# A change to a kernel

A Trainium2 kernel in raw Bass. Each change is traced through the code before it is run; then its result is given, and at the end why.

## The inputs

From the reference program:

~~~python
kernel_name = 'mk_conv_preact_d2_conv_nchw256_r2_3f93f1'
~~~

The reference program's inputs, by name, type and shape:

~~~text
x: float32 [2, 128, 32, 32]
L0_conv_Wq: float32 [8, 16, 16]
L0_conv_bq: float32 [8, 16]
L0_conv_Wk: float32 [8, 16, 16]
L0_conv_bk: float32 [8, 16]
L0_conv_Wv: float32 [8, 16, 16]
L0_conv_bv: float32 [8, 16]
L0_conv_Wp: float32 [8, 16, 16]
L0_conv_bp: float32 [8, 16]
L1_conv_conv_w: float32 [128, 1, 7, 7]
L1_conv_conv_b: float32 [128]
L1_conv_ln_g: float32 [128]
L1_conv_ln_b: float32 [128]
L1_conv_w1: float32 [128, 512]
L1_conv_b1: float32 [512]
L1_conv_w2: float32 [512, 128]
L1_conv_b2: float32 [128]
~~~

## The kernel

This version passes the check below. Parts that the changes do not touch are left out, as marked.

~~~python
from contextlib import ExitStack
import concourse.bass as bass
from concourse import mybir
F32 = mybir.dt.float32
BF16 = mybir.dt.bfloat16
F32R = mybir.dt.float32r
ACT = mybir.ActivationFunctionType
ALU = mybir.AluOpType
AX = mybir.AxisListType
P = 128
B = 2
HEADS, D = 8, 16
SIDE = 32
N = SIDE * SIDE
T = B * HEADS
NT = N // P
HALF = N // 2
PARTS = 2
TERMS = 3
STACK = TERMS * D
ROWS = STACK + PARTS
MAXIMA, VALUES = 64, 0
CELLS = 3
Q_ORDER = (0, 0, 1)
K_ORDER = (0, 1, 0)
SCALE = float(D) ** -0.5
VW = 32
PR = 4
KS = 7
PAD = KS // 2
WIDE = SIDE + 2 * PAD
PADDED = WIDE * WIDE
SHIFTS = 4
CG = P // SHIFTS
GROUPS = P // CG
SPAN = 2
TAPS = GROUPS * KS * SPAN
HID = 4 * P
FC = HID // P
PE_RUNS = (7, 10)
DVE_TAPS = (12, 14)
PE_TAPS = tuple(n // SPAN * KS + n % SPAN * SHIFTS for n in PE_RUNS)
PE_ROWS = tuple(-(-n // SPAN) for n in PE_RUNS)
POOL_TAPS = KS * KS - PE_TAPS[0] - DVE_TAPS[0]
PIECES = ((0, 0, N), (1, 0, HALF), (1, HALF, N))
OUTPUTS = PIECES[:-1] + ((1, HALF, HALF + N // 4), (1, HALF + N // 4, N))
SPLIT = tuple(max(SIDE // 2, SIDE // 2 + n - 1 - PAD) for n in PE_ROWS)
TOP = tuple(n + PAD for n in SPLIT)
GN_EPS = 1e-5
LN_EPS = 1e-6
(C_GROUP, C_WQ, C_WK) = range(0, 3 * P, P)
(V_BQ, V_BK, V_BP, V_CB, V_G, V_B, V_B2, V_B1) = range(3 * P, 3 * P + 8)
C_SOON = V_B1 + FC
(C_WV, C_WP, C_ID, C_CENTRE, C_MEAN, C_ONES, C_MASK) = range(C_SOON, C_SOON + 7 * P, P)
C_TAPS = C_MASK + CG
C_CONV = C_TAPS + TAPS
C_END = C_CONV + KS * KS
SUMS_INSIDE = 2 * (2 * KS - 2)
AHEAD = 2 * NT - 3
LATER = 2
UT_AT = 128
GN_AT = 384
TURN_AT = 4
BANKS = (4, 5, 7)
FINISH = {(HEADS, 6): ("oc", 0), (HEADS + 1, 0): ("oc", 1), (HEADS + 1, 2): ("proj", 0), (HEADS + 1, 6): ("proj", 1),
          (T - 2, 4): ("mean",), (T - 2, 6): ("var",)}
def uses_of_banks():
    uses = []
    for n in range(T * NT):
        t, j = divmod(n, NT)
        uses += [("half", n, c) for c in range(2)]
        if j == TURN_AT:
            uses.append(("turn", t))
        if (t, j) in FINISH:
            uses.append(FINISH[t, j])
    return uses
def cell_of(t):
    return t % CELLS * N
def build(nc, x, wpack, bvrow, ones3, w1, w2, out):
    pad_dram = nc.dram_tensor("pad_dram", (P, PADDED + SHIFTS), F32, kind="Internal").ap()
    uses = uses_of_banks()
    bank_of = {use: BANKS[n % len(BANKS)] for n, use in enumerate(uses)}
    previous = {use: uses[n - len(BANKS)] for n, use in enumerate(uses) if n >= len(BANKS)}
    with ExitStack() as ctx:
        def sb(name, shape, dt=F32):
            return ctx.enter_context(nc.sbuf_tensor(name, shape, dt))
        def sem(name):
            return ctx.enter_context(nc.semaphore(name))
        xs = sb("xs", [P, B, N])
        xn = sb("xn", [P, B, N])
        w = sb("w", [P, C_END])
        bv = sb("bv", [P, 1])
        bout = sb("bout", [P, 1])
        hl = sb("hl", [P, B, 2, PARTS, N], F32R)
        qs = sb("qs", [P, CELLS * N], F32R)
        ks = sb("ks", [P, CELLS * N], F32R)
        minus = sb("minus", [PARTS, N])
        yc2 = sb("yc2", [P, B, N])
        diag = sb("diag", [P, N])
        va = sb("va", [P, T * NT * VW])
        pr = sb("pr", [P, PR, N])
        mx = sb("mx", [P, 2, NT])
        mparts = sb("mparts", [P, 2, PARTS * NT], F32R)
        mrows = sb("mrows", [PARTS * NT, 2, P], F32R)
        u = sb("u", [P, 2, 2 * P])
        us = sb("us", [P, 2, 2 * P])
        rden = sb("rden", [P, 2, 4, 2])
        ot = sb("ot", [P, NT, T * D])
        rowsums = sb("rowsums", [P, SIDE, KS])
        inside = sb("inside", [P, N])
        nshift = sb("nshift", [P, B])
        oc = sb("oc", [P, B, N])
        x1 = xs
        xpad = sb("xpad", [P, PADDED + SHIFTS])
        xr = sb("xr", [P, GROUPS, PADDED + SHIFTS])
        wt = sb("wt", [P, TAPS, CG])
        gn_tiles = [[sb(f"gn{k}_{n}", [P, m]) for n, m in (("stats", 12), ("chan", 2), ("dev", 1), ("spread", 1),
                                                           ("vareps", 1), ("rstd", 1), ("mean", 1))]
                    for k in range(2 * B)]
        variance = sb("variance", [P, len(PIECES), N // 4])
        vareps = sb("vareps", [P, len(PIECES), NT])
        rstd = sb("rstd", [P, len(PIECES), NT])
        zeros = sb("zeros", [P, NT])
        power = sb("power", [P, NT])
        loaded = sb("loaded", [P, 1])
        warm = sb("warm", [P, HALF], BF16)
        b1s = sb("b1s", [P, FC])
        w1s = sb("w1s", [P, HID])
        w1g = sb("w1g", [P, HID])
        w2s = sb("w2s", [P, FC, P])
        ps = ctx.enter_context(nc.psum_tensor("ps", [P, 8, HALF], F32))
        sm = [ps[:, 2 * i:2 * i + 2, :].rearrange("p a n -> p (a n)") for i in range(2)]
        st = [ps[:, b, :] for b in (4, 5)]
        pv = ps[:, 6, :]
        mi = ps[:, 7, :]
        def bank(*use):
            return ps[:, bank_of[use], :]
        def mt_of(s):
            return (bank("turn", s - 1) if s else mi)[0:PARTS * NT, 0:P]
        def ut_of(t):
            return (bank("turn", t + 1) if t + 1 < T else mi)[:, UT_AT:UT_AT + 2 * P]
        def otp_of(t):
            return (us[:, t % 2, :] if t < T - 2 else ut_of(t)).rearrange("p (k q v) -> p q k v", q=4, v=VW)
        halves = [hl[:, b, :, :, :].rearrange("p i r n -> p (i r n)").bitcast(F32) for b in range(B)]
        spare = halves[1]
        acc = [spare[:, b * N:(b + 1) * N] for b in range(B)]
        acc_pool = halves[0][:, 0:N]
        product = halves[0][:, N:2 * N]
        y = [xn[:, b, :] for b in range(B)]
        yc = [yc2[:, b, :] for b in range(B)]
        sq = y
        yn = yc2
        hid = [halves[0].rearrange("p (f n) -> p f n", f=FC), pr]
        fin = [oc[:, b, :] for b in range(B)]
        lower = ps[:, 4:6, :].rearrange("p a n -> p (a n)")
        upper = ps[:, 6:8, :].rearrange("p a n -> p (a n)")
        projected = [sm, [upper, lower]]
        conv_out = sm[0]
        centred = sm[1]
        mlp_out = lower
        lnb = mi[:, GN_AT + 4 * B + 1:GN_AT + 4 * B + 1 + FC]
        def var_out(k):
            return sm[0][:, 0:quarter(k)] if k == 0 else pv[:, P * k:P * k + quarter(k)]
        def scale_out(k):
            return sm[0] if k == 0 else mi
        def quarter(k):
            return (PIECES[k][2] - PIECES[k][1]) // 4
        def tiles(k):
            return (PIECES[k][2] - PIECES[k][1]) // P
        def var_turned(k):
            return sm[0][:, HALF:HALF + NT] if k == 0 else pv[:, 3 * P + NT * k:3 * P + NT * k + tiles(k)]
        out_v = pv[:, 0:2 * P]
        ident = w[:, C_ID:C_ID + P]
        centre = w[:, C_CENTRE:C_CENTRE + P]
        group = w[:, C_GROUP:C_GROUP + P]
        ones = w[:, C_ONES:C_ONES + P]
        def vec(c, n=1):
            return w[:, c:c + n]
        def image(tile):
            return tile.rearrange("p (a c) -> p a c", c=SIDE)
        def window(k, tap):
            _, lo, hi = PIECES[k]
            dy, dx = tap // KS, tap % KS
            return xpad[:, 0:PADDED].rearrange("p (a c) -> p a c", c=WIDE)[
                :, lo // SIDE + dy:hi // SIDE + dy, dx:dx + SIDE]
        def weight(tap):
            return w[:, C_CONV + tap:C_CONV + tap + 1]
        made = {}
        def S(name, b=None):
            full = name if b is None else f"{name}_{b}"
            if full not in made:
                made[full] = sem(full)
            return made[full]
        s_ready = sem("s_ready")
        max_done = sem("max_done")
        m_step = sem("m_step")
        mt_ready = sem("mt_ready")
        mt_done = sem("mt_done")
        s_mrow = [sem(f"s_mrow{r}") for r in range(2)]
        st_ready = sem("st_ready")
        exp_done = sem("exp_done")
        pv_done = sem("pv_done")
        u_ready = sem("u_ready")
        us_ready = sem("us_ready")
        ot_ready = sem("ot_ready")
        rd_ready = sem("rd_ready")
        ot_done = sem("ot_done")
        block = ctx.enter_context(nc.Block())
        def gn_out(n, k):
            where = bank(("mean", "var")[k]) if n == B else mi
            return where[:, GN_AT + 2 * n + k:GN_AT + 2 * n + k + 1]
        def gn_half(v, n, c, source, *arrived):
            v.wait_ge(*arrived)
            nc.vector.bn_stats(gn_tiles[n][0][:, 6 * c:6 * c + 6],
                               source[:, c * HALF:(c + 1) * HALF]).then_inc(S("gn_stats"), 1)
        def gn_aggregate(v, n):
            v.wait_ge(S("gn_stats"), 2 * n + 2)
            nc.vector.bn_aggr(gn_tiles[n][1][:, :], gn_tiles[n][0][:, :]).then_inc(S("gn_chan"), 1)
        def gn_spread(v, n):
            _, chan, dev, spread, _, _, mean = gn_tiles[n]
            v.wait_ge(S("gn_mean"), n + 1)
            v.wait_ge(S("gn_chan"), n + 1)
            nc.vector.tensor_copy(mean[:, :], gn_out(n, 0)).then_inc(S("gn_mean2"), 1)
            v.wait_ge(S("gn_mean2"), n + 1)
            nc.vector.tensor_tensor(dev[:, :], chan[:, 0:1], mean[:, :], ALU.subtract).then_inc(S("gn_dev"), 1)
            v.wait_ge(S("gn_dev"), n + 1)
            nc.vector.scalar_tensor_tensor(out=spread[:, :], in0=dev[:, :], scalar=dev[:, 0:1], in1=chan[:, 1:2],
                                           op0=ALU.mult, op1=ALU.add).then_inc(S("gn_spread"), 1)
        def gn_vareps(v, n):
            v.wait_ge(S("gn_var"), n + 1)
            nc.vector.tensor_scalar(gn_tiles[n][4][:, :], gn_out(n, 1), GN_EPS, None, ALU.add)\
                .then_inc(S("gn_ve"), 1)
        def gn_shift(v, n):
            rs, mean = gn_tiles[n][5:7]
            v.wait_ge(S("gn_rstd"), n + 1)
            nc.vector.tensor_scalar(nshift[:, n - B:n - B + 1], mean[:, 0:1], rs[:, 0:1], -1.0, ALU.mult, ALU.mult)\
                .then_inc(S("gn_shift"), 1)
        def gn_apply(v, n, source, dest, done):
            rs, mean = gn_tiles[n][5:7]
            v.wait_ge(S("gn_rstd"), n + 1)
            nc.vector.tensor_scalar(dest, source, mean[:, 0:1], rs[:, 0:1],
                                    ALU.subtract, ALU.mult).then_inc(done, 1)
        def gn_pe_mean(t, n):
            t.wait_ge(S("gn_chan"), n + 1)
            nc.tensor.matmul(gn_out(n, 0), group, gn_tiles[n][1][:, 0:1], start=True, stop=True)\
                .then_inc(S("gn_mean"), 1)
        def gn_pe_var(t, n):
            t.wait_ge(S("gn_spread"), n + 1)
            nc.tensor.matmul(gn_out(n, 1), group, gn_tiles[n][3][:, :], start=True, stop=True)\
                .then_inc(S("gn_var"), 1)
        def gn_pool(g, n):
            ve, rs = gn_tiles[n][4:6]
            g.wait_ge(S("gn_ve"), n + 1)
            nc.gpsimd.tensor_tensor(rs[:, :], ve[:, :], power[:, 0:1], ALU.pow).then_inc(S("gn_rstd"), 1)
        def stack(queue, i, t, n, blocks=range(TERMS)):
            order, dst = ((Q_ORDER, qs), (K_ORDER, ks))[i]
            queue.wait_ge(S(f"part{i}{n}", t // HEADS), 2 - t // HEADS)
            h = t % HEADS
            for g in blocks:
                if order[g] == n:
                    queue.dma_start(
                        dst[MAXIMA + g * D:MAXIMA + (g + 1) * D, cell_of(t):cell_of(t) + N].bitcast(F32),
                        hl[h * D:(h + 1) * D, t // HEADS, i, n, :].bitcast(F32)).then_inc(S("stack", t), 16)
        def whole_stack(queue, t):
            for n in range(PARTS):
                for i in range(2):
                    stack(queue, i, t, n)
        def second_stack(queue, t):
            queue.wait_ge(S("stack", t), 16 * 2 * TERMS)
            cols = slice(cell_of(t), cell_of(t) + N)
            for side in (qs, ks):
                queue.dma_start(side[VALUES:VALUES + STACK, cols].bitcast(F32),
                                side[MAXIMA:MAXIMA + STACK, cols].bitcast(F32)).then_inc(S("second", t), 16)
        inner = xpad[:, 0:PADDED].rearrange("p (a c) -> p a c", c=WIDE)[:, PAD:PAD + SIDE, PAD:PAD + SIDE]
        def x1_rows(b, lo, hi):
            return (image(x1[:, 0, :]) if b == 0 else inner)[:, lo // SIDE:hi // SIDE, :]
        def ends(b, h):
            return ((0, TOP[b] * WIDE), (TOP[b] * WIDE, (SIDE + PE_ROWS[b] - 1) * WIDE))[h]
        def fill_directly(queue, h, shifts):
            lo, hi = ends(1, h)
            queue.wait_ge(S("xpad", 1), h + 1)
            for half in range(2):
                queue.wait_ge(S(f"conv{half}", 0), 1)
            for s in shifts:
                for g in range(GROUPS):
                    queue.dma_start(xr[s * CG:(s + 1) * CG, g, lo:hi], xpad[g * CG:(g + 1) * CG, lo + s:hi + s])\
                        .then_inc(S(f"rep{h}", 1), 16)
# ... lines 288 to 310 left out
            def row_max(s):
                sp.wait_ge(mt_done, s + 1)
                sp.dma_start(qs[VALUES + STACK:VALUES + ROWS, cell_of(s):cell_of(s) + N].bitcast(F32)
                             .rearrange("r (i p) -> r i p", p=P),
                             mrows[:, s % 2, :].bitcast(F32)).then_inc(s_mrow[s % 2], 16)
            def next_stacks(t):
                if t + 2 < T:
                    sp.wait_ge(s_ready, NT * t)
                    whole_stack(sp, t + 2)
                if t >= 2:
                    sp.wait_ge(st_ready, 2 * NT * (t - 1))
                second_stack(sp, t + 1)
            def send_pad(b, h):
                lo, hi = ends(b, h)
                sp.wait_ge(S("xpad", b), h + 1)
                sp.dma_start(pad_dram[:, lo + h * (SHIFTS - 1):hi + SHIFTS - 1],
                             xpad[:, lo + h * (SHIFTS - 1):hi + SHIFTS - 1]).then_inc(S(f"pad_sent{h}", b), 16)
            def fill(b, h):
                lo, hi = ends(b, h)
                sp.wait_ge(S(f"pad_sent{h}", b), 16)
                for s in range(SHIFTS):
                    sp.dma_start(xr[s * CG:(s + 1) * CG, :, lo:hi],
                                 pad_dram[:, lo + s:hi + s].rearrange("(g c) n -> c g n", c=CG))\
                        .then_inc(S(f"rep{h}", b), 16)
# ... lines 335 to 353 left out
        def _(g):
            nc.gpsimd.memset(power[:, :], -0.5).then_inc(S("power"), 1)
            nc.gpsimd.memset(zeros[:, :], 0.0).then_inc(S("power"), 1)
            nc.gpsimd.memset(warm[:, :], 0.0).then_inc(S("warm"), 1)
            nc.gpsimd.memset(va[:, :], 0.0).then_inc(S("va0"), 1)
            g.wait_ge(S("va0"), 1)
            nc.gpsimd.memset(va[:, :].rearrange("p (t v) -> p t v", v=VW)[:, :, D:D + 1], 1.0).then_inc(S("va0"), 1)
            nc.gpsimd.memset(minus[:, :], -1.0).then_inc(S("minus"), 1)
            g.wait_ge(S("power"), 2)
            gn_pool(g, 0)
            gn_pool(g, 1)
            g.wait_ge(S("w"), 16)
            def split_max(s):
                r = s % 2
                if s >= 2:
                    g.wait_ge(mt_ready, s - 1)
                g.wait_ge(max_done, NT * s + NT)
                high, low = (mparts[:, r, n * NT:(n + 1) * NT] for n in range(PARTS))
                nc.gpsimd.tensor_copy(high, mx[:, r, :]).then_inc(m_step, 1)
                g.wait_ge(m_step, 2 * s + 1)
                nc.gpsimd.tensor_tensor(low, mx[:, r, :], high, ALU.subtract).then_inc(m_step, 1)
            def low_part(i):
                g.wait_ge(S(f"part{i}0", 1), 1)
                g.wait_ge(S(f"copied{i}"), 1)
                nc.gpsimd.tensor_tensor(hl[:, 1, i, 1, :], hl[:, 1, i, 1, :].bitcast(F32), hl[:, 1, i, 0, :].bitcast(F32),
                                        ALU.subtract).then_inc(S(f"part{i}1", 1), 1)
            split_max(0)
            for i in range(2):
                low_part(i)
            split_max(1)
            nc.gpsimd.memset(xpad[:, :], 0.0).then_inc(S("xpad0"), 1)
            nc.gpsimd.tensor_tensor(
                wt[:, :, :], w[:, C_TAPS:C_CONV].rearrange("p (m a) -> p m a", a=1).broadcast_to([P, TAPS, CG]),
                w[:, C_MASK:C_MASK + CG].rearrange("p (a c) -> p a c", a=1).broadcast_to([P, TAPS, CG]),
                ALU.mult).then_inc(S("wt"), 1)
            g.wait_ge(S("w1"), 16)
            nc.gpsimd.tensor_scalar(w1g[:, :], w1s[:, :], vec(V_G), 0.0, ALU.mult, ALU.add).then_inc(S("w1g"), 1)
            def added(out, a, b):
                n = steps[0]
                if n:
                    g.wait_ge(S("inside"), n)
                else:
                    g.wait_ge(S("w"), 16)
                if b is None:
                    nc.gpsimd.tensor_scalar(out, a, 1.0, 0.0, ALU.mult, ALU.add).then_inc(S("inside"), 1)
                else:
                    nc.gpsimd.tensor_tensor(out, a, b, ALU.add).then_inc(S("inside"), 1)
                steps[0] += 1
            def sums_inside(line, tap, spread, middle):
                added(line(0), tap(PAD), tap(PAD + 1))
                for d in range(PAD + 2, KS):
                    added(line(0), line(0), tap(d))
                for i in range(PAD):
                    added(line(i + 1), line(i), tap(PAD - 1 - i))
                added(spread, middle, None)
                added(line(SIDE - 1), tap(0), tap(1))
                for d in range(2, PAD + 1):
                    added(line(SIDE - 1), line(SIDE - 1), tap(d))
                for i in range(PAD - 1):
                    added(line(SIDE - 2 - i), line(SIDE - 1 - i), tap(PAD + 1 + i))
            steps = [0]
            def rows_inside():
                sums_inside(lambda a: rowsums[:, a, :], lambda d: w[:, C_CONV + d * KS:C_CONV + (d + 1) * KS],
                            rowsums[:, PAD + 1:SIDE - PAD, :],
                            rowsums[:, PAD:PAD + 1, :].broadcast_to([P, SIDE - 2 * PAD - 1, KS]))
            def taps_inside():
                sums_inside(lambda c: image(inside)[:, :, c], lambda d: rowsums[:, :, d],
                            image(inside)[:, :, PAD + 1:SIDE - PAD],
                            image(inside)[:, :, PAD:PAD + 1].broadcast_to([P, SIDE, SIDE - 2 * PAD - 1]))
            def pad_image():
                g.wait_ge(S("xpad0"), 1)
                g.wait_ge(S("projected"), 2)
                nc.gpsimd.tensor_tensor(inner, image(xs[:, 0, :]), image(oc[:, 0, :]), ALU.add).then_inc(S("xpad", 0), 2)
                g.wait_ge(S("xpad", 0), 2)
                nc.gpsimd.tensor_copy(image(x1[:, 0, :]), inner).then_inc(S("x1", 0), 1)
            def conv_taps(lo, hi):
                for k in range(lo, hi):
                    tap = PE_TAPS[0] + DVE_TAPS[0] + k
                    if k == 0:
                        g.wait_ge(S("xpad", 0), 2)
                        nc.gpsimd.tensor_scalar(image(acc_pool), window(0, tap), weight(tap), 0.0, ALU.mult, ALU.add)\
                            .then_inc(S("pool_tap"), 1)
                    else:
                        g.wait_ge(S("pool_tap"), k)
                        nc.gpsimd.tensor_scalar(image(product), window(0, tap), weight(tap), 0.0, ALU.mult, ALU.add)\
                            .then_inc(S("pool_product"), 1)
                        g.wait_ge(S("pool_product"), k)
                        nc.gpsimd.tensor_tensor(acc_pool, acc_pool, product, ALU.add).then_inc(S("pool_tap"), 1)
            def ln_pow(k):
                g.wait_ge(S("ln_ve"), k + 1)
                nc.gpsimd.tensor_tensor(rstd[:, k, 0:tiles(k)], vareps[:, k, 0:tiles(k)], power[:, 0:tiles(k)],
                                        ALU.pow).then_inc(S("ln_rstd"), 1)
            split_max(2)
            rows_inside()
            split_max(3)
            taps_inside()
            for s in range(4, HEADS + 4):
                split_max(s)
            pad_image()
            g.wait_ge(S("stack", HEADS - 1), 16 * 2 * TERMS)
            conv_taps(0, 2)
            split_max(T - 4)
            conv_taps(2, 5)
            split_max(T - 3)
            conv_taps(5, 8)
            split_max(T - 2)
            conv_taps(8, 11)
            split_max(T - 1)
            conv_taps(11, POOL_TAPS)
            gn_pool(g, B)
            ln_pow(0)
            gn_pool(g, B + 1)
            ln_pow(1)
            ln_pow(2)
        @block.scalar
        def _(a):
            a.wait_ge(S("power"), 2)
            nc.scalar.activation(loaded[:, :], zeros[:, 0:1], ACT.Exp).then_inc(S("loaded"), 1)
            a.wait_ge(S("w_soon"), 16)
            a.wait_ge(S("va0"), 2)
            def values(b):
                a.wait_ge(S("projv", b), 1)
                for c in range(2):
                    for j in range(4):
                        last = nc.scalar.activation(
                            va[:, :].rearrange("p (t j v) -> p j t v", j=NT, v=VW)
                            [:, 4 * c + j, b * HEADS:(b + 1) * HEADS, 0:D],
                            st[c][:, j * P:(j + 1) * P].rearrange("p (h d) -> p h d", d=D), ACT.Copy)
                last.then_inc(S("va", b), 1)
            def copy_max(s):
                a.wait_ge(mt_ready, s + 1)
                if s >= 2:
                    a.wait_ge(s_mrow[s % 2], 16 * (s // 2))
                nc.scalar.activation(mrows[:, s % 2, :], mt_of(s), ACT.Copy).then_inc(mt_done, 1)
            for i in range(2):
                for c in range(2):
                    a.wait_ge(S(f"proj{i}", 0), c + 1)
                    cols = slice(c * HALF, (c + 1) * HALF)
                    nc.scalar.activation(hl[:, 0, i, 0, cols], sm[i][:, cols], ACT.Identity, bias=vec(V_BQ + i))\
                        .then_inc(S(f"part{i}0", 0), 1)
            stack(nc.scalar, 1, 0, 0, (0,))
            values(0)
            for i in range(2):
                a.wait_ge(S(f"proj{i}", 1), 2)
                nc.scalar.activation(hl[:, 1, i, 0, :], projected[1][i], ACT.Identity, bias=vec(V_BQ + i))\
                    .then_inc(S(f"part{i}0", 1), 1)
                nc.scalar.activation(hl[:, 1, i, 1, :].bitcast(F32), projected[1][i], ACT.Identity, bias=vec(V_BQ + i))\
                    .then_inc(S(f"copied{i}"), 1)
            copy_max(0)
            values(1)
            def copy_u(t):
                a.wait_ge(pv_done, NT * t + NT)
                if t >= 2:
                    a.wait_ge(ot_ready, t - 1)
                nc.scalar.activation(u[:, t % 2, :], out_v, ACT.Copy).then_inc(u_ready, 1)
            def head(t, also={}):
                for j in range(NT):
                    n = NT * t + j
                    for c in range(2):
                        a.wait_ge(st_ready, 2 * n + c + 1)
                        if c == 0 and n >= PR:
                            a.wait_ge(pv_done, n - PR + 1)
                        nc.scalar.activation(pr[:, n % PR, c * HALF:(c + 1) * HALF], bank("half", n, c), ACT.Exp,
                                             scale=SCALE).then_inc(exp_done, 1)
                    if j == LATER - 1 and t:
                        copy_u(t - 1)
                    if j == TURN_AT and t + 1 < T:
                        copy_max(t + 1)
                        if t:
                            copy_turned(t - 1)
                    if j in also:
                        also[j]()
            def copy_turned(t):
                if t >= 2:
                    a.wait_ge(ot_done, t - 1)
                nc.scalar.activation(us[:, t % 2, :], ut_of(t), ACT.Copy).then_inc(us_ready, 1)
            def copy_oc(c):
                a.wait_ge(S("ot_T", 0), c + 1)
                nc.scalar.activation(oc[:, 0, c * HALF:(c + 1) * HALF], bank("oc", c), ACT.Copy).then_inc(S("oc", 0), 1)
            def copy_proj(c):
                a.wait_ge(S("bout"), 1)
                a.wait_ge(S("projp", 0), c + 1)
                nc.scalar.activation(oc[:, 0, c * HALF:(c + 1) * HALF], bank("proj", c), ACT.Identity, bias=bout[:, 0:1])\
                    .then_inc(S("projected"), 1)
            def border(b):
                rs, mean = gn_tiles[B + b][5:7]
                a.wait_ge(S("gn_shift"), b + 1)
                a.wait_ge(S("inside"), SUMS_INSIDE)
                if b:
                    a.wait_ge(S("scale"), 1)
                nc.scalar.activation(diag[:, :], inside[:, :], ACT.Identity, bias=vec(V_CB), scale=nshift[:, b:b + 1])\
                    .then_inc(S("border"), 1)
            def ln_square(k):
                b, lo, hi = PIECES[k]
                a.wait_ge(S("centred"), k + 1)
                nc.scalar.activation(sq[b][:, lo:hi], centred[:, lo:hi], ACT.Square).then_inc(S("sq"), 1)
            def ln_centred(k):
                b, lo, hi = PIECES[k]
                nc.scalar.activation(yc[b][:, lo:hi], centred[:, lo:hi], ACT.Copy).then_inc(S("yc"), 1)
            also = {HEADS: {6: lambda: copy_oc(0)}, HEADS + 1: {0: lambda: copy_oc(1), 2: lambda: copy_proj(0), 6: lambda: copy_proj(1)},
                    T - 2: {6: lambda: border(0)}, T - 1: {4: lambda: ln_square(0)}}
            for t in range(T):
                head(t, also.get(t, {}))
            def gelus(k, first=0, end=FC):
                b, lo, hi = PIECES[k]
                for f in range(first, end):
                    a.wait_ge(S("hid"), FC * k + f + 1)
                    a.wait_ge(S("b1"), 1)
                    nc.scalar.activation(hid[b][:, f, lo:hi], sm[f % 2][:, lo:hi], ACT.Gelu,
                                         bias=b1s[:, f:f + 1]).then_inc(S("gelu"), 1)
            copy_u(T - 1)
            ln_centred(0)
            a.wait_ge(S("ot_T", 1), 1)
            nc.scalar.activation(oc[:, 1, 0:HALF], lower[:, 0:HALF], ACT.Copy).then_inc(S("oc", 1), 1)
            gelus(0)
            a.wait_ge(S("rep0", 1), 16 * SHIFTS * GROUPS)
            fill_directly(nc.scalar, 1, range(SHIFTS // 2, SHIFTS))
            border(1)
            ln_square(1)
            ln_centred(1)
            gelus(1, 0, 2)
            ln_square(2)
            ln_centred(2)
            gelus(1, 2)
            gelus(2)
        @block.vector
        def _(v):
            def low_part(i, c):
                v.wait_ge(S(f"part{i}0", 0), c + 1)
                cols = slice(c * HALF, (c + 1) * HALF)
                nc.vector.scalar_tensor_tensor(out=hl[:, 0, i, 1, cols], in0=sm[i][:, cols], scalar=vec(V_BQ + i),
                                               in1=hl[:, 0, i, 0, cols].bitcast(F32), op0=ALU.add, op1=ALU.subtract)\
                    .then_inc(S(f"part{i}1", 0), 1)
            for c in range(2):
                gn_half(v, 0, c, xs[:, 0, :], S(f"x_half{c}"), 16)
            gn_aggregate(v, 0)
            gn_spread(v, 0)
            gn_vareps(v, 0)
            gn_apply(v, 0, xs[:, 0, :], xn[:, 0, :], S("xn", 0))
            for c in range(2):
                gn_half(v, 1, c, xs[:, 1, :], S("x_1"), 16)
            gn_aggregate(v, 1)
            v.wait_ge(S("w_soon"), 16)
            low_part(0, 0)
            gn_spread(v, 1)
            low_part(0, 1)
            low_part(1, 0)
            gn_vareps(v, 1)
            low_part(1, 1)
            gn_apply(v, 1, xs[:, 1, :], xn[:, 1, :], S("xn", 1))
            v.wait_ge(S("value_bias"), 1)
            nc.vector.tensor_tensor(bout[:, :], mi[:, GN_AT + 4 * B:GN_AT + 4 * B + 1], vec(V_BP), ALU.add)\
                .then_inc(S("bout"), 1)
            v.wait_ge(S("lnb"), 1)
            nc.vector.tensor_tensor(b1s[:, :], lnb, vec(V_B1, FC), ALU.add).then_inc(S("b1"), 1)
            def maxima(s, i):
                v.wait_ge(s_ready, NT * s + (i + 1))
                if i == 0 and s >= 2:
                    v.wait_ge(m_step, 2 * s - 2)
                nc.vector.tensor_reduce(mx[:, s % 2, i:i + 1], sm[(NT * s + i) % 2], AX.X, ALU.max).then_inc(max_done, 1)
            def normalise(t):
                r = t % 2
                if t < T - 2:
                    v.wait_ge(us_ready, t + 1)
                else:
                    v.wait_ge(ot_ready, t + 1)
                nc.vector.reciprocal(rden[:, r, :, :], otp_of(t)[:, :, :, D]).then_inc(rd_ready, 1)
                v.wait_ge(rd_ready, t + 1)
                nc.vector.tensor_tensor(
                    ot[:, :, t * D:(t + 1) * D].rearrange("p (q k) d -> p q k d", k=2),
                    otp_of(t)[:, :, :, 0:D],
                    rden[:, r, :, :].rearrange("p q (k a) -> p q k a", a=1).broadcast_to([P, 4, 2, D]), ALU.mult).then_inc(ot_done, 1)
            def head(t, also={}):
                for j in range(NT):
                    maxima(*divmod(NT * t + j + AHEAD, NT))
                    if j == TURN_AT and t:
                        normalise(t - 1)
                    if j in also:
                        also[j]()
            def conv_taps(k, lo, hi=None):
                b, first, end = PIECES[k]
                before = DVE_TAPS[b] * (k - b)
                sums = image(acc[b][:, first:end])
                for n in range(lo, DVE_TAPS[b] if hi is None else min(hi, DVE_TAPS[b])):
                    tap = PE_TAPS[b] + n
                    if n == 0:
                        v.wait_ge(S("xpad", b), 2)
                        if b == 0:
                            v.wait_ge(S("stack", T - 1), 16 * 2 * TERMS)
                        nc.vector.tensor_scalar(sums, window(k, tap), weight(tap), 0.0, ALU.mult, ALU.add)\
                            .then_inc(S("dve_tap", b), 1)
                    else:
                        v.wait_ge(S("dve_tap", b), before + n)
                        nc.vector.scalar_tensor_tensor(out=sums, in0=window(k, tap), scalar=weight(tap), in1=sums,
                                                       op0=ALU.mult, op1=ALU.add).then_inc(S("dve_tap", b), 1)
            def conv_sum(k):
                b, lo, hi = PIECES[k]
                rs = gn_tiles[B + b][5][:, 0:1]
                v.wait_ge(S("dve_tap", b), DVE_TAPS[b] * (k - b + 1))
                if b == 0:
                    v.wait_ge(S("pool_tap"), POOL_TAPS)
                    nc.vector.tensor_tensor(acc[0], acc[0], acc_pool, ALU.add).then_inc(S("acc"), 1)
                    v.wait_ge(S("acc"), 1)
                v.wait_ge(S("border"), b + 1)
                nc.vector.scalar_tensor_tensor(out=acc[b][:, lo:hi], in0=acc[b][:, lo:hi], scalar=rs, in1=diag[:, lo:hi],
                                               op0=ALU.mult, op1=ALU.add).then_inc(S("scaled"), 1)
                v.wait_ge(S("scaled"), k + 1)
                v.wait_ge(S(f"conv{lo // HALF}", b), 1)
                v.wait_ge(S(f"conv{hi // HALF - 1}", b), 1)
                nc.vector.scalar_tensor_tensor(out=y[b][:, lo:hi], in0=conv_out[:, lo:hi], scalar=rs, in1=acc[b][:, lo:hi],
                                               op0=ALU.mult, op1=ALU.add).then_inc(S("y"), 1)
            def ln_copy(k):
                v.wait_ge(S("ln_var"), k + 1)
                nc.vector.tensor_copy(variance[:, k, 0:quarter(k)], var_out(k)).then_inc(S("ln_row"), 1)
            def ln_eps(k):
                v.wait_ge(S("ln_turned"), k + 1)
                nc.vector.tensor_scalar(vareps[:, k, 0:tiles(k)], var_turned(k), LN_EPS, None, ALU.add)\
                    .then_inc(S("ln_ve"), 1)
            def ln_diag(k):
                v.wait_ge(S("ln_rstd"), k + 1)
                if k:
                    v.wait_ge(S("scale"), k)
                nc.vector.tensor_tensor(
                    diag[:, 0:tiles(k) * P].rearrange("p (i c) -> p i c", c=P),
                    ident.rearrange("p (a c) -> p a c", a=1).broadcast_to([P, tiles(k), P]),
                    rstd[:, k, 0:tiles(k)].rearrange("p (i a) -> p i a", a=1).broadcast_to([P, tiles(k), P]), ALU.mult)\
                    .then_inc(S("diag"), 1)
            def ln_apply(k):
                b, lo, hi = PIECES[k]
                v.wait_ge(S("scale"), k + 1)
                v.wait_ge(S("yc"), k + 1)
                nc.vector.tensor_tensor(yn[:, b, lo:hi], yc[b][:, lo:hi], scale_out(k)[:, 0:hi - lo], ALU.mult)\
                    .then_inc(S("yn"), 1)
            def output(k):
                for b, lo, hi in OUTPUTS[k:] if k == len(PIECES) - 1 else OUTPUTS[k:k + 1]:
                    v.wait_ge(S("mlp"), k + 1)
                    nc.vector.scalar_tensor_tensor(out=image(fin[b][:, lo:hi]), in0=image(mlp_out[:, lo:hi]),
                                                   scalar=vec(V_B2), in1=x1_rows(b, lo, hi),
                                                   op0=ALU.add, op1=ALU.add).then_inc(S("fin"), 1)
            def residual_padded(c):
                lo, hi = (0, SPLIT[1] * SIDE) if c == 0 else (SPLIT[1] * SIDE, N)
                if c == 0:
                    v.wait_ge(S("pool_tap"), POOL_TAPS)
                    v.wait_ge(S("dve_tap", 0), DVE_TAPS[0])
                    for h in range(2):
                        v.wait_ge(S(f"pad_sent{h}", 0), 16)
                    v.wait_ge(S("projp", 1), 2)
                nc.vector.scalar_tensor_tensor(out=inner[:, lo // SIDE:hi // SIDE, :], in0=image(lower[:, lo:hi]),
                                               scalar=bout[:, 0:1], in1=image(xs[:, 1, lo:hi]),
                                               op0=ALU.add, op1=ALU.add).then_inc(S("xpad", 1), 1)
            for k in range(AHEAD):
                maxima(*divmod(k, NT))
            for t in range(T - 2):
                head(t)
            for k in range(NT * (T - 2) + AHEAD, NT * T):
                maxima(*divmod(k, NT))
            for c in range(2):
                gn_half(v, B, c, x1[:, 0, :], S("x1", 0), 1)
            gn_aggregate(v, B)
            conv_taps(0, 0, 2)
            normalise(T - 3)
            conv_taps(0, 2, 4)
            gn_spread(v, B)
            conv_taps(0, 4, 5)
            conv_taps(0, 5, 8)
            gn_vareps(v, B)
            conv_taps(0, 8, 10)
            gn_shift(v, B)
            conv_taps(0, 10)
            conv_sum(0)
            normalise(T - 2)
            ln_copy(0)
            ln_eps(0)
            ln_diag(0)
            normalise(T - 1)
            ln_apply(0)
            v.wait_ge(S("ot_T", 1), 2)
            nc.vector.tensor_copy(oc[:, 1, HALF:N], lower[:, HALF:N]).then_inc(S("oc_low"), 1)
            for c in range(2):
                residual_padded(c)
            for c in range(2):
                v.wait_ge(S("xpad", 1), 2)
                nc.vector.bn_stats(gn_tiles[B + 1][0][:, 6 * c:6 * c + 6],
                                   inner[:, c * SIDE // 2:(c + 1) * SIDE // 2, :]).then_inc(S("gn_stats"), 1)
            gn_aggregate(v, B + 1)
            conv_taps(1, 0, 4)
            gn_spread(v, B + 1)
            conv_taps(1, 4, 8)
            gn_vareps(v, B + 1)
            conv_taps(1, 8, 10)
            gn_shift(v, B + 1)
            conv_taps(1, 10)
            conv_taps(2, 0, 2)
            output(0)
            conv_taps(2, 2, 7)
            conv_sum(1)
            conv_taps(2, 7, 9)
            ln_copy(1)
            conv_taps(2, 9, 10)
            ln_eps(1)
            conv_taps(2, 10, 13)
# ... lines 755 to 765 left out
        def _(t_):
            def project(b, i, lo=0, hi=2):
                t_.wait_ge(S("xn", b), 1)
                if b:
                    t_.wait_ge(*((S("va", 0), 1) if i else (S("bout"), 1)))
                for c in range(lo, hi):
                    last = nc.tensor.matmul(projected[b][i][:, c * HALF:(c + 1) * HALF], vec(C_WQ + i * P, P),
                                            xn[:, b, c * HALF:(c + 1) * HALF], start=True, stop=True)
                    last.then_inc(S(f"proj{i}", b), 1)
            def project_v(b, lo, hi):
                t_.wait_ge(S("w"), 16)
                if b:
                    t_.wait_ge(S("copied1"), 1)
                for j in range(lo, hi):
                    o = st[j // 4][:, (j % 4) * P:(j % 4 + 1) * P]
                    last = nc.tensor.matmul(o, xn[:, b, j * P:(j + 1) * P], vec(C_WV, P), start=True, stop=True)
                if hi == NT:
                    last.then_inc(S("projv", b), 1)
            def value_bias():
                t_.wait_ge(S("bv"), 16)
                t_.wait_ge(S("w"), 16)
                t_.wait_ge(S("gn_ve"), B)
                nc.tensor.matmul(mi[:, GN_AT + 4 * B:GN_AT + 4 * B + 1], vec(C_WP, P), bv[:, :], start=True, stop=True)\
                    .then_inc(S("value_bias"), 1)
            def first_bias():
                t_.wait_ge(S("w1"), 16)
                t_.wait_ge(S("gn_ve"), B)
                for f in range(FC):
                    last = nc.tensor.matmul(lnb[:, f:f + 1], w1s[:, f * P:(f + 1) * P], vec(V_B), start=True, stop=True)
                last.then_inc(S("lnb"), 1)
            def keep_busy(n, where=pv):
                for _ in range(n):
                    nc.tensor.matmul(where, warm[:, 0:P], warm[:, :], start=True, stop=True)
# ... lines 799 to 828 left out
            def free(*use):
# ... lines 830 to 843 left out
                elif kind == "proj":
                    t_.wait_ge(S("projected"), of[0] + 1)
                elif kind == "mean":
                    t_.wait_ge(S("gn_mean2"), B + 1)
                elif kind == "var":
                    t_.wait_ge(S("gn_ve"), B + 1)
            def turn_max(s):
                t_.wait_ge(m_step, 2 * s + 2)
                nc.tensor.transpose(mt_of(s), mparts[:, s % 2, :].bitcast(F32), ident).then_inc(mt_ready, 1)
            def turn_u(t):
                t_.wait_ge(u_ready, t + 1)
                for i in range(2):
                    last = nc.tensor.transpose(ut_of(t)[:, i * P:(i + 1) * P], u[:, t % 2, i * P:(i + 1) * P], ident)
                last.then_inc(ot_ready, 1)
            def scores_t(n, c):
                t, j = divmod(n, NT)
                free("half", n, c)
                if j == 0 and c == 0:
                    t_.wait_ge(S("second", t), 32)
                    t_.wait_ge(s_mrow[t % 2], 16 * (t // 2 + 1))
                rows = slice(VALUES, VALUES + ROWS)
                nc.tensor.matmul(bank("half", n, c), ks[rows, cell_of(t) + j * P:cell_of(t) + (j + 1) * P],
                                 qs[rows, cell_of(t) + c * HALF:cell_of(t) + (c + 1) * HALF],
                                 start=True, stop=True).then_inc(st_ready, 1)
            def times_v(n):
                t, j = divmod(n, NT)
                if j == 0 and t:
                    t_.wait_ge(u_ready, t)
                t_.wait_ge(exp_done, 2 * n + 2)
                for q in range(4):
                    last = nc.tensor.matmul(out_v[q * VW:(q + 1) * VW, :], va[:, n * VW:(n + 1) * VW],
                                            pr[:, n % PR, 2 * P * q:2 * P * (q + 1)],
                                            start=(j == 0), stop=(j == NT - 1))
                last.then_inc(pv_done, 1)
            def both_scores(n):
                for c in range(2):
                    scores_t(n, c)
                    if n + AHEAD < NT * T:
                        scores(n + AHEAD, c)
            def head(t, also=()):
                for j in range(NT):
                    n = NT * t + j
                    both_scores(n)
                    if j == TURN_AT:
                        free("turn", t)
                        if t:
                            turn_u(t - 1)
                        if t + 1 < T:
                            turn_max(t + 1)
                    if n < LATER:
                        keep_busy(2)
                    if (t, j) in FINISH:
                        finish(*FINISH[t, j])
                    if n >= LATER:
                        times_v(n - LATER)
                    for at, function, *arguments in also:
                        if at == j:
                            function(*arguments)
            def finish(kind, *of):
# ... lines 903 to 908 left out
                elif kind == "proj":
                    t_.wait_ge(S("oc", 0), of[0] + 1)
                    nc.tensor.matmul(bank("proj", *of), vec(C_WP, P), oc[:, 0, of[0] * HALF:(of[0] + 1) * HALF],
                                     start=True, stop=True).then_inc(S("projp", 0), 1)
                elif kind == "mean":
                    gn_pe_mean(t_, B)
                elif kind == "var":
                    gn_pe_var(t_, B)
            for i in range(2):
                t_.wait_ge(S(f"part{i}1", 0), 2)
            keep_busy(3, sm[0][:, 0:HALF])
            for k in range(AHEAD):
                for c in range(2):
                    scores(k, c)
# ... lines 923 to 954 left out
            def banks(k):
                _, lo, hi = PIECES[k]
                return [slice(c, c + HALF) for c in range(lo, hi, HALF)]
            def centre_out(k):
                b = PIECES[k][0]
                t_.wait_ge(S("y"), k + 1)
                t_.wait_ge(S("b1"), 1)
                for cols in banks(k):
                    last = nc.tensor.matmul(centred[:, cols], centre, y[b][:, cols], start=True, stop=True)
                last.then_inc(S("centred"), 1)
            def ln_var(k):
                b, lo, _ = PIECES[k]
                t_.wait_ge(S("sq"), k + 1)
                if k == 2:
                    t_.wait_ge(S("ln_ve"), 2)
                for q in range(4):
                    last = nc.tensor.matmul(var_out(k)[q * VW:(q + 1) * VW, :], w[:, C_MEAN:C_MEAN + VW],
                                            sq[b][:, lo + q * quarter(k):lo + (q + 1) * quarter(k)],
                                            start=True, stop=True)
                last.then_inc(S("ln_var"), 1)
            def ln_turn(k):
                t_.wait_ge(S("ln_row"), k + 1)
                for n in range(quarter(k) // P):
                    last = nc.tensor.matmul(var_turned(k).rearrange("p (q n) -> p q n", n=quarter(k) // P)[:, :, n],
                                            variance[:, k, n * P:(n + 1) * P], ident[:, 0:P:VW],
                                            start=True, stop=True)
                last.then_inc(S("ln_turned"), 1)
            def ln_scale(k):
                t_.wait_ge(S("diag"), k + 1)
                if k:
                    t_.wait_ge(S("yn"), k)
                for c in range(len(banks(k))):
                    last = nc.tensor.matmul(scale_out(k)[:, c * HALF:(c + 1) * HALF], ones,
                                            diag[:, c * HALF:(c + 1) * HALF], start=True, stop=True)
                last.then_inc(S("scale"), 1)
# ... lines 990 to 1071 left out
def kernel(**inputs):
# ... lines 1073 to 1075 left out
    def get(name):
        return np.ascontiguousarray(inputs[name])
    def heads_on_diagonal(m):
        full = np.zeros((P, P), m.dtype)
        for h in range(HEADS):
            full[h * D:(h + 1) * D, h * D:(h + 1) * D] = m[h].T
        return full
# ... lines 1083 to 1086 left out
    mask = np.tile(np.eye(CG, dtype=f32), (SHIFTS, 1))
# ... lines 1088 to 1109 left out
    args = [nc.dram_tensor(n, a.shape, mybir.dt.from_np(a.dtype), kind="ExternalInput").ap()
            for n, a in arrays.items()]
    out = nc.dram_tensor("out", (B, P, N), F32, kind="ExternalOutput").ap()
# ... lines 1113 to 1116 left out
~~~

## The check

Each version is built for the chip and then run in the instruction-level simulator with its race detector on. The run must end, and the outputs must be finite and agree with the reference within bounds. A version can fail by a data race, a semaphore race, a deadlock, NaN or inf, wrong values, a read of memory that it has not written, or a refusal by the build. The simulator fills memory that was never written with NaN and refuses most reads of bytes that still belong to an earlier tile.

## Change 1, to the kernel above

~~~diff
--- before.py
+++ after.py
@@ -56,14 +56,14 @@
 C_CONV = C_TAPS + TAPS
 C_END = C_CONV + KS * KS
 SUMS_INSIDE = 2 * (2 * KS - 2)
-AHEAD = 2 * NT - 3
+AHEAD = 2 * NT - 4
 LATER = 2
 UT_AT = 128
 GN_AT = 384
-TURN_AT = 4
+TURN_AT = 5
 BANKS = (4, 5, 7)
 FINISH = {(HEADS, 6): ("oc", 0), (HEADS + 1, 0): ("oc", 1), (HEADS + 1, 2): ("proj", 0), (HEADS + 1, 6): ("proj", 1),
-          (T - 2, 4): ("mean",), (T - 2, 6): ("var",)}
+          (T - 2, 5): ("mean",), (T - 2, 6): ("var",)}
 def uses_of_banks():
     uses = []
     for n in range(T * NT):
@@ -551,7 +551,7 @@
                 b, lo, hi = PIECES[k]
                 nc.scalar.activation(yc[b][:, lo:hi], centred[:, lo:hi], ACT.Copy).then_inc(S("yc"), 1)
             also = {HEADS: {6: lambda: copy_oc(0)}, HEADS + 1: {0: lambda: copy_oc(1), 2: lambda: copy_proj(0), 6: lambda: copy_proj(1)},
-                    T - 2: {6: lambda: border(0)}, T - 1: {4: lambda: ln_square(0)}}
+                    T - 2: {7: lambda: border(0)}, T - 1: {4: lambda: ln_square(0)}}
             for t in range(T):
                 head(t, also.get(t, {}))
             def gelus(k, first=0, end=FC):
~~~

### Trace

1. Diff, in order.
- `AHEAD` 13 -> 12: lead of `scores` and `maxima` over `scores_t`; banks of `sm[0]`, `sm[1]`; `s_ready`, `max_done`.
- `TURN_AT` 4 -> 5: place of `turn_u`, `turn_max`, `copy_max`, `copy_turned`, `normalise`, and of the "turn" use in `BANKS` (4, 5, 7).
- `FINISH`: "mean" moves from (14,4) to (14,5); `gn_mean`.
- ScalarE `border(0)` moves from (14,6) to (14,7); `diag`, `border`.

2. Are scores and maxima still complete? The prologue does k = 0..11 on both queues. PE adds n+12: head 0 gives 12..19, and n = 115 (t=14, j=3) gives 127. Vector heads 0..13 end at 8·13+7+12 = 123; the loop `range(NT * (T - 2) + AHEAD, NT * T)` is 124..127. No gap and no duplicate.

3. Does the maximum exist before its turn? `turn_max(t+1)` waits `m_step` 2t+4, so `split_max(t+1)` needs `max_done` 8t+16, index 8t+15. That is issued at j=3, and the turn is at j=5; the old pair was 2 and 4. For t=0, index 15 is at n=3. For t=14, 127 is at j=3. Closed with the same gap.

4. Stacks. Scores of s=t+2 start at n=8t+4, j=4 (formerly 3). `next_stacks(t)` waits `s_ready` 8t and `st_ready` 16(t-1), both met before head t's turn. The cell of t+2 is that of t-1, whose scores finished at `s_ready` 8t. The later turn moves `row_max` by the same one step, so no inversion appears.

5. Bank rotation. PE issues h50, h51, turn, h60, h61, h70, matching `uses_of_banks`; at (14,5) both put turn before mean. In an ordinary head h70 follows turn in the bank. New predecessors: oc0 at (8,6) and proj1 at (9,6) now follow turn. ScalarE frees those at j=5 through `copy_max` and `copy_turned`, needing no PE work of j=6. The "turn" branch of `free` is left out, but halves already depend on it.

6. At t=14 the uses are turn, mean, h60, h61, var. Var now shares mean's bank. Does its matmul race with the Vector read? The printed `free` branch for "mean" waits `gn_mean2` B+1, which `tensor_copy(mean…)` raises. `gn_pe_var` also waits `gn_spread`, later in that same chain. No PSUM collision there.

7. Can that chain cycle? `gn_spread(v, B)` follows `normalise(13)`, which waits `us_ready` 14 from `copy_turned(13)` at ScalarE (14,5). That needs `turn_u(13)`, issued at PE (14,5) before mean. Mean needs `gn_chan` 3, after maxima 127, issued at j=3. All precede var at j=6. Then h(15,0,0) waits `gn_ve` 3, reachable from var alone.

8. `copy_turned` has no wait on `ot_ready`. It follows `copy_max(t+1)`, which waits for `turn_max`, issued after `turn_u`; the Trainium skill says matmuls complete in program order, so the transpose has landed.

9. oc0 reads `ot` of head 7. `normalise(7)` follows Vector (8,5), maxima index 81, produced at PE n=69, also j=5. PE reaches oc0 at j=6, so there is no cycle; this margin is smaller than before.

10. `border(0)` at j=7 needs `gn_shift` 1, which depends on var at PE j=6. The j=7 halves follow h60 and h61 in their banks, already exponentiated. `conv_sum(0)` waits `border`, and nothing printed between PE j=6 and j=7 needs it.

11. Head 15: the turn use has index 273, bank 4, and h70 (276) reuses it. It must wait for `normalise(14)`, after `conv_sum(0)`. ScalarE stops in `ln_square(0)` after exp j=4, waiting `centred`. PE can still pass j=5: h50 follows h31, h51 follows h40, turn follows h41. `turn_u(14)` needs `copy_u(14)` from j=1. So `centre_out(0)` may sit at j=4 or 5. `ln_turn(0)` depends on `normalise(14)` and so must come after the j=5 turn. The lists of `also` calls are left out.

12. `conv_out` is `sm[0]`; its last score, 126, moves to j=2 of head 14, and 127 to j=3. The convolution's place and waits are left out, so a too early call cannot be excluded; no printed line shows one. The tail is unchanged: h61, h70, h71 keep banks 7, 4, 5.

13. The closest new access is var over mean's bank, closed by `gn_mean2`. The two constants move together and every printed chain stays acyclic. The forecast is a pass, with residual deadlock risk in the unprinted PE placements.

Verdict before the run: it passes the check (chance of passing: 77 in 100).

### Result

The version passed the check. It also gave the right result on a Trainium2 chip.

## Why change 1 passed

A near version deadlocked:

~~~text
DeadlockException: Deadlock detected!
simulate(): machine quiescent with 14 timeline(s) still parked — deadlock:
  Core 0: PE waits for DVE, DVE waits for ACT, ACT waits for PE.
  Core 0: PE is stuck at I-3765 (EventSemaphore, just before kernel.py:856): gn_mean2 (Sem221) is 2 and must be >= 3. DVE I-1855 (TensorCopy, kernel.py:223) would add 1, but comes 5 instructions after I-1846, where DVE is stuck; 1 more instruction would add to it.
  Core 0: DVE is stuck at I-1846 (Reciprocal, kernel.py:620): us_ready (Sem111) is 13 and must be >= 14. ACT I-1340 (Activation, kernel.py:529) 
~~~

From that version to this one:

~~~diff
--- before.py
+++ after.py
@@ -64,5 +64,5 @@
 BANKS = (4, 5, 7)
 FINISH = {(HEADS, 6): ("oc", 0), (HEADS + 1, 0): ("oc", 1), (HEADS + 1, 2): ("proj", 0), (HEADS + 1, 6): ("proj", 1),
-          (T - 2, 4): ("mean",), (T - 2, 6): ("var",)}
+          (T - 2, 5): ("mean",), (T - 2, 6): ("var",)}
 def uses_of_banks():
     uses = []
@@ -552,5 +552,5 @@
                 nc.scalar.activation(yc[b][:, lo:hi], centred[:, lo:hi], ACT.Copy).then_inc(S("yc"), 1)
             also = {HEADS: {6: lambda: copy_oc(0)}, HEADS + 1: {0: lambda: copy_oc(1), 2: lambda: copy_proj(0), 6: lambda: copy_proj(1)},
-                    T - 2: {6: lambda: border(0)}, T - 1: {4: lambda: ln_square(0)}}
+                    T - 2: {7: lambda: border(0)}, T - 1: {4: lambda: ln_square(0)}}
             for t in range(T):
                 head(t, also.get(t, {}))
~~~

The tight place is head 14, where "mean", "var" and the turn share the rotation of `BANKS`. `previous` pairs each use with the one three places earlier. With `TURN_AT = 5` and `(T - 2, 5): ("mean",)`, the order is turn, mean, h60, h61, var. So `free` for var waits for `gn_mean2` of at least 3, and the turn waits for no group statistic.

The near version keeps mean at (14,4). Its order is mean, h50, h51, turn, so `free("turn", t)` waits for `gn_mean2` 3. That is raised by the `tensor_copy` in `gn_spread(v, B)`, behind `normalise(T - 3)`. The message shows the Vector engine at that `reciprocal` with `us_ready` 13 of 14. The missing increment is `copy_turned(13)`. ScalarE issues it after `copy_max(15)`, which waits for `turn_max(15)`, behind the same `free`. The ScalarE part of the message is cut, so its exact stop is likely `copy_max(15)`.

The rule comes from the code: a turn must not inherit a bank whose release depends on that turn. Moving mean to j=5 satisfies it. Whether `border(0)` at 6 alone would also pass is not run; the printed chain shows no need for the move.

The trace in hindsight. The forecast was right. Steps 6 and 7 decided it: mean's bank passes to var, and the chain `turn_u(13)`, `copy_turned(13)`, `normalise(13)`, `gn_mean2` starts before mean. Recounted: maxima end at 123, then 124 to 127; the turn of head 15 is use 273 in bank 4, and h70 is 276; h50, h51 and turn of head 15 follow h31, h40 and h41. Steps 11 and 12 rested on left-out lines, the `also` lists and the convolution's place; the pass settles their deadlock doubt for the simulator, and the chip run gave the right result. Step 5 also leaned on the unprinted "turn" branch of `free`. The trace did not say what mean left at j=4 would do.

To carry over. When a step moves within a static bank rotation, recount which use inherits each bank, and check that the release it then waits for does not depend, through the other engines' program order, on the waiting use itself.
